# A change to a kernel

A Trainium2 kernel in raw Bass. Each change is traced through the code before it is run; then its result is given, and at the end why.

## The inputs

The reference program's inputs, by name, type and shape:

~~~text
x: float32 [4, 512, 256]
ctx_1024: float32 [4, 512, 256]
L0_xattn_ln_q_g: float32 [256]
L0_xattn_ln_q_b: float32 [256]
L0_xattn_ln_k_g: float32 [256]
L0_xattn_ln_k_b: float32 [256]
L0_xattn_ln_v_g: float32 [256]
L0_xattn_ln_v_b: float32 [256]
L0_xattn_w_q: float32 [256, 256]
L0_xattn_w_k: float32 [256, 256]
L0_xattn_w_v: float32 [256, 256]
L0_xattn_w_fc: float32 [256, 256]
L0_xattn_b_fc: float32 [256]
~~~

## The kernel

This version passes the check below.

~~~python
from contextlib import ExitStack
import concourse.bass as bass
from concourse import mybir
F32 = mybir.dt.float32
BF16 = mybir.dt.bfloat16
F32R = mybir.dt.float32r
ALU = mybir.AluOpType
ACT = mybir.ActivationFunctionType
AX = mybir.AxisListType
P = 128
B, S, DM = 4, 512, 256
HEADS, HD = 16, 16
G = 4
UNITS = HEADS // G
T = S // P
FT = DM // P
ROWS = 3 * HD
SIDE = 64
PAIRS = G // 2
MROWS = 3
TILES = T * G
QUADS = T * UNITS
LEAD = 28
LAG = 2
MT_AT = TILES - 6
SLOTS = [e for m in range(TILES * UNITS) for e in ([("max", m // TILES)] if m % TILES == MT_AT else []) + [("tile", m)]]
RING = {slot: n % 3 for n, slot in enumerate(SLOTS)}
EPS = 1e-5
SCALE = float(HD) ** -0.5
QPARTS = ((0, 0, 2), (2, 1, 1))
KPARTS = ((0, 2), (2, 1))
EARLY_OUT = {(11, 3): (0, 0), (13, 3): (0, 1), (QUADS, 0): (0, 2)}
EARLY_PAIRS = 2
DMA = 16
def build(nc, x, ctx_in, wq, wk, wv, wfc, ln_cols, b_fc, eye, out):
    with ExitStack() as stack:
        def sb(name, shape, dt=F32):
            return stack.enter_context(nc.sbuf_tensor(name, shape, dt))
        def sem(name):
            return stack.enter_context(nc.semaphore(name))
        q_rows = nc.dram_tensor("q_rows", (B, 2, 3, HD, HEADS // 2, S), F32, kind="Internal").ap()
        k_rows = nc.dram_tensor("k_rows", (B, 2, 3, HD, HEADS // 2, S), F32, kind="Internal").ap()
        unit_out = nc.dram_tensor("unit_out", (B, UNITS, G, 32, S), F32, kind="Internal").ap()
        recip_rows = nc.dram_tensor("recip_rows", (B - 1, HEADS, S), F32, kind="Internal").ap()
        ident = sb("ident", [P, P])
        ident_b = sb("ident_b", [P, P], BF16)
        w_sb = {n: sb("w_" + n, [P, FT, DM]) for n in ("q", "k", "v", "fc")}
        lnc = sb("lnc", [P, 6, FT])
        bias = sb("bias", [P, DM])
        eps = sb("eps", [P, 1])
        warm = sb("warm", [P, 1])
        heat = sb("heat", [P, S], BF16)
        xin = sb("xin", [P, B * T, DM])
        cin = sb("cin", [P, B * T, DM])
        xn = sb("xn", [P, 2, T, DM])
        stats = sb("stats", [P, 2 * T, 6])
        mv = sb("mv", [P, 2 * T, 2])
        std = sb("std", [P, 2 * T])
        newton = sb("newton", [P, 4, 2 * T])
        rstd = sb("rstd", [P, 2 * T])
        lnT = sb("lnT", [P, 3, FT, S])
        parts = sb("parts", [P, 4, 2, S], F32R)
        v_all = sb("v_all", [P, B * T, DM])
        qs = sb("qs", [P, UNITS, PAIRS, S], F32R)
        ks = sb("ks", [P, UNITS, PAIRS, S], F32R)
        neg_max = sb("neg_max", [P, 4, 2, PAIRS, T])
        m_rest = sb("m_rest", [P, 2, PAIRS * T])
        m_parts = sb("m_parts", [P, 2, 2, MROWS, PAIRS * T], BF16)
        m_rows = sb("m_rows", [MROWS * G * T, 2, P], F32R)
        v_st = sb("v_st", [P, UNITS, T, G, 32])
        zeros = sb("zeros", [P, T * G * HD])
        probs = sb("probs", [P, 4, G, S])
        o_sb = sb("o_sb", [P, 2, S])
        heads_out = cin[:, :, :].rearrange("p a b -> p (a b)").rearrange("p (h t) -> p h t", h=2)
        sums = sb("sums", [P, B - 1, S // 8])
        recips = sb("recips", [P, B - 1, S // 8])
        r_all = sb("r_all", [P, 2, B * S])
        ctxT = sb("ctxT", [P, 2, 2, S])
        ps = stack.enter_context(nc.psum_tensor("ps", [P, 8, S], F32))
        trn = [ps[:, k] for k in (0, 1, 2, 3)]
        prj = [ps[:, k] for k in (4, 5, 6, 7)]
        vps, vps_last = [ps[:, k] for k in (4, 5)], [ps[:, k] for k in (0, 6)]
        st_ps = [ps[:, k] for k in (0, 1, 7)]
        mx_ps = [ps[:, 2 + 2 * k:4 + 2 * k] for k in range(2)]
        early_mx = ps[:, 6:8]
        pv_ps = ps[:, 6]
        fc_ps = [[ps[:, k, 0:DM] for k in own] for own in ((4, 5, 2, 3), (0, 1, 7, 6))]
        mt_ps = [bank[:, 0:P // 2].bitcast(BF16)[0:MROWS * G * T, :] for bank in st_ps]
        s_x01, s_lx, s_lc, s_cst, s_wq, s_w = (sem("s_x01"), sem("s_lx"), sem("s_lc"), sem("s_cst"), sem("s_wq"),
                                               sem("s_w"))
        s_ib, s_eps = sem("s_ib"), sem("s_eps")
        s_bs, s_mv, s_sd, s_nw, s_xn = sem("s_bs"), sem("s_mv"), sem("s_sd"), sem("s_nw"), sem("s_xn")
        s_tr, s_tev, s_prj, s_vprj, s_vev = sem("s_tr"), sem("s_tev"), sem("s_prj"), sem("s_vprj"), sem("s_vev")
        s_p1, s_rest, s_xr = sem("s_p1"), sem("s_rest"), sem("s_xr")
        s_pw = [sem(f"s_pw{k}") for k in range(4)]
        s_load = [sem(f"s_load{g}") for g in range(UNITS)]
        s_mrow = [sem(f"s_mrow{g}") for g in range(UNITS)]
        s_ones, s_vones = sem("s_ones"), sem("s_vones")
        s_mx, s_red, s_mstep, s_mp, s_mt, s_mtev = (sem("s_mx"), sem("s_red"), sem("s_mstep"), sem("s_mp"),
                                                    sem("s_mt"), sem("s_mtev"))
        s_st, s_exp, s_vst, s_pv, s_oev = sem("s_st"), sem("s_exp"), sem("s_vst"), sem("s_pv"), sem("s_oev")
        s_ow = [sem(f"s_ow{k}") for k in range(2)]
        s_dh, s_ds, s_rc, s_rw, s_rr = sem("s_dh"), sem("s_ds"), sem("s_rc"), sem("s_rw"), sem("s_rr")
        s_ct, s_fc, s_fin, s_out = sem("s_ct"), sem("s_fc"), sem("s_fin"), sem("s_out")
        x_t = x.rearrange("b (t p) d -> b p t d", p=P)
        c_t = ctx_in.rearrange("b (t p) d -> b p t d", p=P)
        out_t = out.rearrange("b (t p) d -> b p t d", p=P)
        def is_zero(b):
            return isinstance(b, int) and b == 0
        def before(slot, last):
            n = SLOTS.index(slot)
            for k in range(1, len(SLOTS)):
                other = SLOTS[(n - k) % len(SLOTS)]
                if last and n >= k and other == ("max", UNITS - 1):
                    continue
                if RING[other] == RING[slot]:
                    return other, n - k < 0
        def wait_bank(eng, b, slot, last=False):
            (kind, k), wraps = before(slot, last)
            if is_zero(b) and wraps:
                return
            if kind == "tile":
                eng.wait_ge(s_exp, TILES * UNITS * (b - 1 if wraps else b) + k + 1)
            else:
                eng.wait_ge(s_mtev, UNITS * (b - 1 if wraps else b) + k + 2)
        s_zero, s_warm, s_heat = sem("s_zero"), sem("s_warm"), sem("s_heat")
        s_own = {e: sem("s_own_" + e) for e in ("sp", "dve", "pe")}
        def wait_alone(eng, name, semaphore, value):
            eng.wait_ge(semaphore, value)
            eng.sem_inc(s_own[name], 1)
        block = stack.enter_context(nc.Block())
        @block.sync
        def _(sp):
            def load_inputs(b):
                sp.dma_start(xin[:, bass.ts(b, T)], x_t[b]).then_inc(s_lx, DMA)
                sp.dma_start(cin[:, bass.ts(b, T)], c_t[b]).then_inc(s_lc, DMA)
            def write_parts(b, own=range(4)):
                for k in own:
                    wait_alone(sp, "sp", s_rest, 4 * b + k + 1)
                    if k < 2:
                        for row, part, n in QPARTS:
                            dst = q_rows[b, k % 2, row:row + n].rearrange("c d h t -> (d h) c t")
                            src = parts[:, k, part, :].bitcast(F32).unsqueeze(1).to_broadcast([P, n, S])
                            sp.dma_start(dst, src).then_inc(s_pw[k], DMA)
                    else:
                        for row, n in KPARTS:
                            dst = k_rows[b, k % 2, row:row + n].rearrange("c d h t -> (d h) c t")
                            sp.dma_start(dst, parts[:, k, 0:n, :].bitcast(F32)).then_inc(s_pw[k], DMA)
            def load_stacks(b, g):
                wait_alone(sp, "sp", s_pw[g // 2], 2 * DMA * (b + 1))
                wait_alone(sp, "sp", s_pw[2 + g // 2], 2 * DMA * (b + 1))
                for rows, dst in ((q_rows, qs), (k_rows, ks)):
                    own = rows[b, g // 2].rearrange("r d (u c i) t -> r d u c i t", u=2, i=2)
                    for i in range(2):
                        src = own[:, :, g % 2, :, i].rearrange("r d c t -> (r d) c t")
                        sp.dma_start(dst[SIDE * i:SIDE * i + ROWS, g].bitcast(F32), src).then_inc(s_load[g], DMA)
            def write_max_rows(w, slot, par):
                wait_alone(sp, "sp", s_mtev, w + 1)
                for i in range(2):
                    first = SIDE * i + ROWS
                    sp.dma_start(qs[first:first + MROWS, slot].bitcast(F32),
                                 m_rows[bass.ts(i, MROWS * PAIRS * T), par, :].bitcast(F32))\
                      .then_inc(s_mrow[slot], DMA)
            def store_unit(b, g):
                u = UNITS * b + g
                wait_alone(sp, "sp", s_oev, u + 1)
                sp.dma_start(unit_out[b, g].rearrange("j r t -> (j r) t"), o_sb[:, g % 2, :])\
                  .then_inc(s_ow[g % 2], DMA)
            def fetch_unit(b, g, last=False):
                u = UNITS * b + g
                wait_alone(sp, "sp", s_ow[g % 2], DMA * (2 * b + g // 2 + 1))
                wait_alone(sp, "sp", s_dh, DMA * u)
                wait_alone(sp, "sp", s_ds, DMA * u)
                rows = 64 * (g % 2)
                if last:
                    sp.dma_start(r_all[rows:rows + 64, g // 2, bass.ts(b, S)],
                                 unit_out[b, g, :, HD:32, :].rearrange("j r t -> r j t")).then_inc(s_ds, DMA)
                else:
                    sp.dma_start(sums[32 * g:32 * g + 32, b, :],
                                 unit_out[b, g, :, HD, :].rearrange("j (c w) -> j c w", c=8)).then_inc(s_ds, DMA)
                sp.dma_start(heads_out[rows:rows + 64, g // 2, bass.ts(b, S)],
                             unit_out[b, g, :, 0:HD, :].rearrange("j r t -> r j t"))\
                  .then_inc(s_dh, DMA)
            def write_recips(b):
                wait_alone(sp, "sp", s_rc, b + 1)
                sp.dma_start(recip_rows[b].rearrange("h (c w) -> (h c) w", c=8), recips[:, b, :])\
                  .then_inc(s_rw, DMA)
            def spread_recips(b):
                wait_alone(sp, "sp", s_rw, DMA * (b + 1))
                wait_alone(sp, "sp", s_rr, UNITS * DMA * b)
                for g in range(UNITS):
                    rows = 64 * (g % 2)
                    src = recip_rows[b, bass.ts(g, G), :].unsqueeze(0).to_broadcast([HD, G, S])
                    sp.dma_start(r_all[rows:rows + 64, g // 2, bass.ts(b, S)], src).then_inc(s_rr, DMA)
            def batch(b, first=False, last=False):
                for g in range(UNITS):
                    if g and not last:
                        wait_alone(sp, "sp", s_st, TILES * (UNITS * b + g))
                        load_stacks(b + 1, g - 1)
                    if g:
                        store_unit(b, g - 1)
                    elif not first:
                        store_unit(b - 1, UNITS - 1)
                    if not (last and g == UNITS - 1):
                        write_max_rows(UNITS * b + g + 1, (g + 1) % UNITS, (g + 1) % 2)
                    if g:
                        fetch_unit(b, g - 1, last)
                    elif not first:
                        fetch_unit(b - 1, UNITS - 1)
                    if g >= 2 and not first:
                        write_recips(b - 1) if g == 2 else spread_recips(b - 1)
                if not last:
                    wait_alone(sp, "sp", s_st, TILES * UNITS * (b + 1))
                    load_stacks(b + 1, UNITS - 1)
            sp.dma_start(xin[:, 0:2], x_t[0][:, 0:2]).then_inc(s_x01, DMA)
            sp.dma_start(xin[:, 2:T], x_t[0][:, 2:T]).then_inc(s_lx, DMA)
            sp.dma_start(ident[:, :], eye).then_inc(s_cst, DMA)
            sp.dma_start(lnc[:, :, :], ln_cols).then_inc(s_cst, DMA)
            sp.dma_start(w_sb["q"][:, :, :], wq.rearrange("(f p) n -> p f n", p=P)).then_inc(s_wq, DMA)
            sp.dma_start(cin[:, 0:T], c_t[0]).then_inc(s_lc, DMA)
            for n, w in (("k", wk), ("v", wv), ("fc", wfc)):
                sp.dma_start(w_sb[n][:, :, :], w.rearrange("(f p) n -> p f n", p=P)).then_inc(s_w, DMA)
            sp.dma_start(bias[:, :], b_fc.partition_broadcast(P)).then_inc(s_w, DMA)
            with sp.Fori(1, B) as i:
                wait_alone(sp, "sp", s_lx, DMA * i)
                wait_alone(sp, "sp", s_lc, DMA * i)
                load_inputs(i)
            write_parts(0)
            wait_alone(sp, "sp", s_ones, 2)
            load_stacks(0, 0)
            load_stacks(0, 1)
            with sp.Fori(1, B - 1) as i:
                write_parts(i)
            load_stacks(0, 2)
            write_parts(B - 1, (0, 1))
            write_max_rows(0, 0, 0)
            write_parts(B - 1, (2, 3))
            load_stacks(0, 3)
            batch(0, first=True)
            with sp.Fori(1, B - 1) as b:
                batch(b)
            batch(B - 1, last=True)
            store_unit(B - 1, UNITS - 1)
            fetch_unit(B - 1, UNITS - 1, last=True)
            with sp.Fori(0, B - 1) as b:
                for h in range(2):
                    wait_alone(sp, "sp", s_fin, T * b + 2 * h + 2)
                    sp.dma_start(out_t[b][:, bass.ts(h, 2)], xin[:, bass.ds(b * T + 2 * h, 2)])\
                      .then_inc(s_out, DMA)
            for first, n in ((0, 2), (2, 1), (3, 1)):
                wait_alone(sp, "sp", s_fin, T * (B - 1) + first + n)
                sp.dma_start(out_t[B - 1][:, first:first + n], xin[:, bass.ds((B - 1) * T + first, n)])\
                  .then_inc(s_out, DMA)
            wait_alone(sp, "sp", s_out, DMA * (2 * B + 1))
        @block.gpsimd
        def _(pool):
            for i in range(2):
                nc.gpsimd.memset(ks[SIDE * i + 32:SIDE * i + 64, :, :, :].bitcast(F32), 1.0).then_inc(s_ones, 1)
            pool.wait_ge(s_ones, 2)
            nc.gpsimd.memset(v_st[:, :, :, :, HD:32], 1.0).then_inc(s_vones, 1)
            nc.gpsimd.memset(zeros[:, :], 0.0).then_inc(s_zero, 1)
            pool.wait_ge(s_zero, 1)
            pool.wait_ge(s_w, 4 * DMA)
            def add_bias(b):
                pool.wait_ge(s_xn, 4 * b + 2)
                nc.gpsimd.tensor_tensor(xin[:, bass.ts(b, T)], xin[:, bass.ts(b, T)],
                                        bias[:, :].unsqueeze(1).to_broadcast([P, T, DM]), ALU.add)\
                  .then_inc(s_xr, 1)
            def minus_max_parts(b, g, first=False):
                w = UNITS * b + g
                pool.wait_ge(s_red, 2 * T * (w + 1))
                if not (first and g < 2):
                    pool.wait_ge(s_mt, w - 1)
                src = neg_max[:, g].rearrange("p i c t -> p i (c t)")
                mp, mr = m_parts[:, g % 2], m_rest[:, :, :]
                none = zeros[:, 0:G * T].rearrange("p (i n) -> p i n", i=2)
                nc.gpsimd.tensor_tensor(mp[:, :, 0, :], src, none, ALU.add).then_inc(s_mstep, 1)
                pool.wait_ge(s_mstep, 4 * w + 1)
                nc.gpsimd.tensor_tensor(mr, src, mp[:, :, 0, :], ALU.subtract).then_inc(s_mstep, 1)
                pool.wait_ge(s_mstep, 4 * w + 2)
                nc.gpsimd.tensor_tensor(mp[:, :, 1, :], mr, none, ALU.add).then_inc(s_mstep, 1)
                pool.wait_ge(s_mstep, 4 * w + 3)
                nc.gpsimd.tensor_tensor(mp[:, :, 2, :], mr, mp[:, :, 1, :], ALU.subtract).then_inc(s_mstep, 1)
                pool.wait_ge(s_mstep, 4 * w + 4)
                pool.sem_inc(s_mp, 1)
            def stage_values(b, g, first=False):
                w = UNITS * b + g
                if not first:
                    pool.wait_ge(s_pv, T * (w - UNITS + 1))
                nc.gpsimd.tensor_tensor(
                    v_st[:, g, :, :, 0:HD],
                    v_all[:, bass.ts(b, T), G * HD * g:G * HD * (g + 1)].rearrange("p t (j d) -> p t j d", j=G),
                    zeros[:, :].rearrange("p (t j d) -> p t j d", t=T, j=G), ALU.add).then_inc(s_vst, 1)
            def divide(b):
                pool.wait_ge(s_dh, DMA * (UNITS * b + 2))
                if b >= 2:
                    pool.wait_ge(s_fc, T * (b - 1))
                if b < B - 1:
                    pool.wait_ge(s_rr, UNITS * DMA * (b + 1))
                else:
                    pool.wait_ge(s_rc, B)
                nc.gpsimd.tensor_tensor(ctxT[:, b % 2, 0, :], heads_out[:, 0, bass.ts(b, S)],
                                        r_all[:, 0, bass.ts(b, S)], ALU.mult).then_inc(s_ct, 1)
                pool.wait_ge(s_dh, DMA * UNITS * (b + 1))
                for t in range(T):
                    if b == B - 1:
                        pool.wait_ge(s_rc, B + 1 + t)
                    nc.gpsimd.tensor_tensor(ctxT[:, b % 2, 1, bass.ts(t, P)], heads_out[:, 1, bass.ts(b * T + t, P)],
                                            r_all[:, 1, bass.ts(b * T + t, P)], ALU.mult).then_inc(s_ct, 1)
            with pool.Fori(0, B - 1) as i:
                add_bias(i)
            minus_max_parts(0, 0, first=True)
            pool.wait_ge(s_vev, 2 * (B - 1))
            stage_values(0, 0, first=True)
            add_bias(B - 1)
            for g in range(1, UNITS):
                minus_max_parts(0, g, first=True)
                stage_values(0, g, first=True)
            pool.wait_ge(s_vev, 2 * B)
            with pool.Fori(1, B - 1) as b:
                for g in range(UNITS):
                    minus_max_parts(b, g)
                    stage_values(b, g)
            for g in range(UNITS):
                minus_max_parts(B - 1, g)
                stage_values(B - 1, g)
                if g < 2:
                    divide(g)
            divide(2)
            divide(3)
        @block.scalar
        def _(act):
            def sqrt_var(b, which=(0, 1)):
                for n in which:
                    act.wait_ge(s_mv, 2 * b + n + 1)
                    nc.scalar.activation(std[:, bass.ts(n, T)], mv[:, bass.ts(n, T), 1], ACT.Sqrt,
                                         bias=eps[:, 0:1]).then_inc(s_sd, 1)
            def transposed(b, n):
                for f in range(FT):
                    k = FT * min(n, 1) + f
                    act.wait_ge(s_tr, 4 * b + k + 1)
                    nc.scalar.activation(lnT[:, n, f, :], trn[k], ACT.Identity,
                                         scale=lnc[:, 2 * n, f:f + 1], bias=lnc[:, 2 * n + 1, f:f + 1])\
                      .then_inc(s_tev, 1)
            def first_parts(b, own):
                for k in own:
                    act.wait_ge(s_prj, 4 * b + k + 1)
                    act.wait_ge(s_pw[k], 2 * DMA * b)
                    nc.scalar.activation(parts[:, k, 0, :], prj[k], ACT.Identity).then_inc(s_p1, 1)
            def values(b, k, vps):
                act.wait_ge(s_vprj, 2 * b + k + 1)
                nc.scalar.activation(v_all[:, bass.ds(b * T + 2 * k, 2)],
                                     vps[k].rearrange("p (t n) -> p t n", t=2), ACT.Identity)\
                  .then_inc(s_vev, 1)
            act.wait_ge(s_eps, 1)
            nc.scalar.activation(warm[:, :], eps[:, :], ACT.Sqrt).then_inc(s_warm, 1)
            sqrt_var(0, (0,))
            act.wait_ge(s_cst, 2 * DMA)
            transposed(0, 0)
            sqrt_var(0, (1,))
            first_parts(0, (0,))
            transposed(0, 1)
            transposed(0, 2)
            first_parts(0, (1,))
            with act.Fori(0, B - 1) as i:
                sqrt_var(i + 1)
                first_parts(i, (2, 3))
                values(i, 0, vps)
                transposed(i + 1, 0)
                values(i, 1, vps)
                transposed(i + 1, 1)
                transposed(i + 1, 2)
                first_parts(i + 1, (0, 1))
            nc.scalar.activation(warm[:, :], eps[:, :], ACT.Exp).then_inc(s_warm, 1)
            first_parts(B - 1, (2, 3))
            values(B - 1, 0, vps_last)
            def max_rows(b, slot, par, bank):
                act.wait_ge(s_mt, UNITS * b + slot + 1)
                if not (is_zero(b) and slot < 2):
                    act.wait_ge(s_mrow[(slot + 2) % UNITS], 2 * DMA * (b if slot < 2 else b + 1))
                nc.scalar.activation(m_rows[:, par, :], mt_ps[bank], ACT.Identity).then_inc(s_mtev, 1)
            def unit_output(b, g):
                u = UNITS * b + g
                act.wait_ge(s_pv, T * (u + 1))
                act.wait_ge(s_ow[g % 2], DMA * (2 * b + g // 2))
                nc.scalar.activation(o_sb[:, g % 2, :], pv_ps, ACT.Identity).then_inc(s_oev, 1)
            def tiles(b, own, last=False, first=False):
                for m in own:
                    g, s, q = m // TILES, m % TILES, m // G
                    if s == MT_AT and not (last and g == UNITS - 1):
                        if g < UNITS - 1:
                            max_rows(b, g + 1, (g + 1) % 2, RING["max", g])
                        else:
                            max_rows(b + 1, 0, 0, RING["max", g])
                    act.wait_ge(s_st, TILES * UNITS * b + m + 1)
                    if s % G == 0:
                        act.wait_ge(s_pv, QUADS * b + max(q - 3, 0 if first or q else -3))
                    nc.scalar.activation(probs[:, q % 4, s % G, :], st_ps[RING["tile", m]], ACT.Exp, scale=SCALE)\
                      .then_inc(s_exp, 1)
                    if s == 4 * LAG - 2 and not (m == s and first):
                        unit_output(b, g - 1) if g else unit_output(b - 1, UNITS - 1)
            max_rows(0, 0, 0, 1)
            values(B - 1, 1, vps_last)
            head = G * LAG
            tiles(0, range(head), first=True)
            with act.Fori(0, B - 1) as b:
                tiles(b, range(head, TILES * UNITS))
                tiles(b + 1, range(head))
            tiles(B - 1, range(head, TILES * UNITS), last=True)
            unit_output(B - 1, UNITS - 1)
        @block.vector
        def _(dve):
            def statistics(b, n):
                head = is_zero(b) and n == 0
                dve.wait_ge(s_x01, DMA) if head else dve.wait_ge((s_lx, s_lc)[n], DMA * (b + 1))
                for t in range(T):
                    if head and t == 2:
                        dve.wait_ge(s_lx, DMA)
                    row = (xin, cin)[n][:, bass.ds(b * T + t, 1), :].rearrange("p a d -> p (a d)")
                    last = nc.vector.bn_stats(stats[:, n * T + t, :], row)
                last.then_inc(s_bs, 1)
                wait_alone(dve, "dve", s_bs, 2 * b + n + 1)
                for t in range(T):
                    last = nc.vector.bn_aggr(mv[:, n * T + t, :], stats[:, n * T + t, :])
                last.then_inc(s_mv, 1)
            def inverse_std(own, done):
                y, y2, vy2, corr = (newton[:, k, own] for k in range(4))
                nc.vector.reciprocal(y, std[:, own]).then_inc(s_nw, 1)
                dve.wait_ge(s_nw, done + 1)
                nc.vector.tensor_tensor(y2, y, y, ALU.mult).then_inc(s_nw, 1)
                dve.wait_ge(s_nw, done + 2)
                nc.vector.scalar_tensor_tensor(out=vy2, in0=mv[:, own, 1], scalar=EPS, in1=y2,
                                               op0=ALU.add, op1=ALU.mult).then_inc(s_nw, 1)
                dve.wait_ge(s_nw, done + 3)
                nc.vector.tensor_scalar(corr, vy2, -0.5, 1.5, ALU.mult, ALU.add).then_inc(s_nw, 1)
                dve.wait_ge(s_nw, done + 4)
                nc.vector.tensor_tensor(rstd[:, own], y, corr, ALU.mult).then_inc(s_nw, 1)
                dve.wait_ge(s_nw, done + 5)
            def normalise(b, n):
                if not is_zero(b):
                    dve.wait_ge(s_tr, 4 * b - 2 + 2 * n)
                for t in range(T):
                    k = n * T + t
                    row = (xin, cin)[n][:, bass.ds(b * T + t, 1), :].rearrange("p a d -> p (a d)")
                    r = nc.vector.tensor_scalar(xn[:, n, t, :], row, mv[:, k, 0:1], rstd[:, k:k + 1],
                                                ALU.subtract, ALU.mult)
                    if t % 2:
                        r.then_inc(s_xn, 1)
            def rest_of(b, k):
                dve.wait_ge(s_p1, 4 * b + k + 1)
                nc.vector.tensor_tensor(parts[:, k, 1, :], prj[k], parts[:, k, 0, :].bitcast(F32), ALU.subtract)\
                  .then_inc(s_rest, 1)
            def max_pair(b, g, k, bank=None):
                t, h = k // 2, k % 2
                dve.wait_ge(s_mx, 2 * T * (UNITS * b + g) + k + 1)
                scores = mx_ps[h] if bank is None else bank
                nc.vector.tensor_reduce(neg_max[:, g, :, h, t], scores, AX.X, ALU.max,
                                        negate=True).then_inc(s_red, 1)
            nc.vector.memset(eps[:, :], EPS).then_inc(s_eps, 1)
            nc.vector.memset(heat[:, :], 0.0).then_inc(s_heat, 1)
            for n in range(2):
                statistics(0, n)
                dve.wait_ge(s_sd, n + 1)
                inverse_std(bass.ts(n, T), 5 * n)
                normalise(0, n)
            dve.wait_ge(s_cst, 2 * DMA)
            nc.vector.tensor_copy(ident_b[:, :], ident[:, :]).then_inc(s_ib, 1)
            def phase1(i, early_pairs=0):
                for n in range(2):
                    statistics(i + 1, n)
                rest_of(i, 0)
                rest_of(i, 1)
                dve.wait_ge(s_sd, 2 * i + 4)
                inverse_std(slice(0, 2 * T), 5 * i + 10)
                normalise(i + 1, 0)
                rest_of(i, 2)
                rest_of(i, 3)
                normalise(i + 1, 1)
                for k in range(early_pairs):
                    max_pair(0, 0, k, early_mx)
            with dve.Fori(0, B - 2) as i:
                phase1(i)
            phase1(B - 2, EARLY_PAIRS)
            rest_of(B - 1, 0)
            rest_of(B - 1, 1)
            for k in range(EARLY_PAIRS, 2 * T):
                max_pair(0, 0, k)
            rest_of(B - 1, 2)
            rest_of(B - 1, 3)
            def recip(b):
                dve.wait_ge(s_ds, DMA * UNITS * (b + 1))
                nc.vector.reciprocal(recips[:, b, :], sums[:, b, :]).then_inc(s_rc, 1)
            for g in range(1, UNITS):
                for k in range(2 * T):
                    max_pair(0, g, k)
            with dve.Fori(1, B) as b:
                for g in range(UNITS):
                    dve.wait_ge(s_mp, UNITS * b + g - UNITS + 1)
                    for k in range(2 * T):
                        max_pair(b, g, k)
                    if g == 2:
                        recip(b - 1)
            def recip_rows_of(half, own):
                dve.wait_ge(s_ds, DMA * (UNITS * (B - 1) + 2 * half + 2))
                nc.vector.reciprocal(r_all[:, half, own], r_all[:, half, own]).then_inc(s_rc, 1)
            def add_input(b, tiles=range(T)):
                dve.wait_ge(s_xr, b + 1)
                for t in tiles:
                    dve.wait_ge(s_fc, T * b + t + 1)
                    dst = xin[:, b * T + t, :]
                    nc.vector.tensor_tensor(dst, fc_ps[b % 2][t], dst, ALU.add)\
                      .then_inc(s_fin, 1)
            recip_rows_of(0, bass.ts(B - 1, S))
            for b in range(B - 2):
                add_input(b)
            add_input(B - 2, (0, 1))
            for t in range(T):
                recip_rows_of(1, bass.ts((B - 1) * T + t, P))
            add_input(B - 2, (2, 3))
            add_input(B - 1)
        @block.tensor
        def _(pe):
            def transposes(b, n):
                if not is_zero(b):
                    pe.wait_ge(s_tev, 6 * b - (4, 0)[n])
                for t in range(T):
                    if t % 2 == 0:
                        pe.wait_ge(s_xn, 4 * b + 2 * n + t // 2 + 1)
                    for f in range(FT):
                        last = nc.tensor.transpose(trn[FT * n + f][:, bass.ts(t, P)],
                                                   xn[:, n, t, bass.ts(f, P)], ident[:, :])
                        if t == T - 1:
                            last.then_inc(s_tr, 1)
            def projection_step(k, f):
                r = nc.tensor.matmul(prj[k], w_sb["qk"[k // 2]][:, f, bass.ts(k % 2, P)], lnT[:, k // 2, f, :],
                                     start=(f == 0), stop=(f == FT - 1))
                if f == FT - 1:
                    r.then_inc(s_prj, 1)
            def projections(b, n, halves=(0, 1)):
                pe.wait_ge(s_tev, 6 * b + 2 * n + 2)
                for k in (2 * n + half for half in halves):
                    if not is_zero(b):
                        if n == 0:
                            pe.wait_ge(s_vev, 2 * b - 1 + k)
                        else:
                            pe.wait_ge(s_rest, 4 * b)
                    for f in range(FT):
                        projection_step(k, f)
            def values_step(k, h, bank):
                for f in range(FT):
                    r = nc.tensor.matmul(bank[:, bass.ts(h, DM)], lnT[:, 2, f, bass.ts(2 * k + h, P)],
                                         w_sb["v"][:, f, :], start=(f == 0), stop=(f == FT - 1))
                if h:
                    r.then_inc(s_vprj, 1)
            def values(b, k):
                pe.wait_ge(s_tev, 6 * b + 6)
                pe.wait_ge(s_rest, 4 * b + k + 1)
                for h in range(2):
                    values_step(k, h, vps[k])
            def max_tile(b, n):
                g, t, j = n // TILES, n % TILES // G, n % G
                b, g = b + g // UNITS, g % UNITS
                if n % TILES == 0:
                    pe.wait_ge(s_load[g], 4 * DMA * (b + 1))
                if is_zero(b) and 0 < n < 2 * EARLY_PAIRS:
                    if j % 2 == 0:
                        pe.wait_ge(s_red, n // 2)
                elif j % 2 == 0 and n:
                    pe.wait_ge(s_red, (TILES * UNITS * b + n % (TILES * UNITS)) // 2 - 1 if isinstance(b, int)
                               else TILES * UNITS // 2 * b + n % (TILES * UNITS) // 2 - 1)
                bank = early_mx if is_zero(b) and n < 2 * EARLY_PAIRS else mx_ps[j // 2]
                i = 1 - j % 2
                own = slice(SIDE * i, SIDE * i + ROWS)
                r = nc.tensor.matmul(bank[:, i, :], qs[own, g, j // 2, bass.ts(t, P)], ks[own, g, j // 2, :],
                                     start=True, stop=True)
                if j % 2:
                    r.then_inc(s_mx, 1)
            def max_transpose(b, slot, par, bank):
                wait_alone(pe, "pe", s_mp, UNITS * b + slot + 1)
                nc.tensor.transpose(mt_ps[bank], m_parts[:, par].rearrange("p i c n -> p (i c n)"), ident_b[:, :])\
                  .then_inc(s_mt, 1)
            def score_tile(b, m, last=False):
                g, t, j = m // TILES, m % TILES // G, m % G
                if m % TILES == 0:
                    pe.wait_ge(s_mrow[g], 2 * DMA * (b + 1))
                wait_bank(pe, b, ("tile", m), last)
                i = j % 2
                own = slice(SIDE * i, SIDE * i + ROWS + MROWS)
                nc.tensor.matmul(st_ps[RING["tile", m]], ks[own, g, j // 2, bass.ts(t, P)], qs[own, g, j // 2, :],
                                 start=True, stop=True).then_inc(s_st, 1)
            def values_product(b, q):
                g, t = q // T, q % T
                u = UNITS * b + g
                if t == 0:
                    pe.wait_ge(s_vst, u + 1)
                    pe.wait_ge(s_oev, u)
                pe.wait_ge(s_exp, TILES * UNITS * b + G * (q + 1))
                for j in range(G):
                    last = nc.tensor.matmul(pv_ps[32 * j:32 * j + 32, :], v_st[:, g, t, j, :], probs[:, q % 4, j, :],
                                            start=(t == 0), stop=(t == T - 1), skip_group_check=True)
                last.then_inc(s_pv, 1)
            def output_tile(b, t):
                if b >= 2:
                    pe.wait_ge(s_fin, T * (b - 2) + t + 1)
                if (b, t) == (1, T - 1):
                    pe.wait_ge(s_oev, B * UNITS)
                pe.wait_ge(s_ct, (T + 1) * b + t + 2)
                for half in range(2):
                    last = nc.tensor.matmul(fc_ps[b % 2][t], ctxT[:, b % 2, half, bass.ts(t, P)],
                                            w_sb["fc"][:, half, :], start=(half == 0), stop=(half == 1))
                last.then_inc(s_fc, 1)
            def quad(b, q, last=False, first=False):
                score, bound = G * q, TILES * UNITS if last else 2 * TILES * UNITS
                for j in range(G):
                    m = score + j
                    if m % TILES == MT_AT and not (last and q // T == UNITS - 1):
                        wait_bank(pe, b, ("max", q // T))
                        if q // T < UNITS - 1:
                            max_transpose(b, q // T + 1, (q // T + 1) % 2, RING["max", q // T])
                        else:
                            max_transpose(b + 1, 0, 0, RING["max", q // T])
                    score_tile(b, m, last)
                    if m + LEAD < bound:
                        max_tile(b, m + LEAD)
                    if j == 1 and q >= LAG:
                        values_product(b, q - LAG)
                    elif j == 1 and not first:
                        values_product(b - 1, QUADS + q - LAG)
                    if last and (q, j) in EARLY_OUT:
                        pe.wait_ge(s_red, TILES * UNITS * B // 2)
                        output_tile(*EARLY_OUT[q, j])
            pe.wait_ge(s_heat, 1)
            for k in range(16):
                nc.tensor.matmul(ps[:, 7], heat[:, 0:P], heat[:, :], start=True, stop=True)
            pe.wait_ge(s_cst, 2 * DMA)
            transposes(0, 0)
            for k in range(4):
                nc.tensor.matmul(ps[:, 7], heat[:, 0:P], heat[:, :], start=True, stop=True)
            pe.wait_ge(s_wq, DMA)
            projections(0, 0, (0,))
            transposes(0, 1)
            projections(0, 0, (1,))
            pe.wait_ge(s_w, 4 * DMA)
            def phase1(i, early=False):
                projections(i, 1)
                values(i, 0)
                transposes(i + 1, 0)
                values(i, 1)
                if early:
                    pe.wait_ge(s_rest, 4 * i + 4)
                    max_tile(0, 0)
                    max_tile(0, 1)
                transposes(i + 1, 1)
                projections(i + 1, 0, (0,))
                if early:
                    max_tile(0, 2)
                    max_tile(0, 3)
                projections(i + 1, 0, (1,))
            with pe.Fori(0, B - 2) as i:
                phase1(i)
            phase1(B - 2, early=True)
            done = B - 1
            steps = [("k", k, f) for k in (2, 3) for f in range(FT)] + [("v", k, h) for k in range(2) for h in range(2)]
            pe.wait_ge(s_ones, 2)
            pe.wait_ge(s_tev, 6 * done + 6)
            pe.wait_ge(s_red, EARLY_PAIRS)
            for n in range(2 * EARLY_PAIRS, LEAD):
                if n == 2 * EARLY_PAIRS + 2:
                    pe.wait_ge(s_rest, 4 * done + 2)
                if n == TILES + 4:
                    pe.wait_ge(s_ib, 1)
                    pe.wait_ge(s_rest, 4 * B)
                    max_transpose(0, 0, 0, 1)
                max_tile(0, n)
                if n % 2 and (n < TILES or n in (TILES + 3, TILES + 5)):
                    kind, k, part = steps.pop(0)
                    if kind == "k":
                        projection_step(k, part)
                    else:
                        if (k, part) == (1, 0):
                            pe.wait_ge(s_rest, 4 * done + 3)
                        values_step(k, part, vps_last[k])
            pe.wait_ge(s_vev, 2 * B - 1)
            quad(0, 0, first=True)
            pe.wait_ge(s_vev, 2 * B)
            pe.wait_ge(s_vones, 1)
            quad(0, 1, first=True)
            with pe.Fori(0, B - 1) as b:
                for q in range(LAG, QUADS):
                    quad(b, q)
                for q in range(LAG):
                    quad(b + 1, q)
            for q in range(LAG, QUADS):
                quad(B - 1, q, last=True)
            output_tile(*EARLY_OUT[QUADS, 0])
            for q in range(QUADS - LAG, QUADS):
                values_product(B - 1, q)
            for b in range(B):
                for t in range(T):
                    if (b, t) not in EARLY_OUT.values():
                        output_tile(b, t)
def kernel(x, ctx_1024, L0_xattn_ln_q_g, L0_xattn_ln_q_b, L0_xattn_ln_k_g, L0_xattn_ln_k_b, L0_xattn_ln_v_g,
           L0_xattn_ln_v_b, L0_xattn_w_q, L0_xattn_w_k, L0_xattn_w_v, L0_xattn_w_fc, L0_xattn_b_fc):
    import numpy as np
    import concourse.bacc as bacc
    from concourse.bass_utils import run_bass_kernel_spmd
    def by_dimension(w):
        return np.ascontiguousarray(np.asarray(w).T.reshape(DM, 2, HEADS // 2, HD).transpose(0, 1, 3, 2)
                                    .reshape(DM, DM))
    vectors = (L0_xattn_ln_q_g, L0_xattn_ln_q_b, L0_xattn_ln_k_g, L0_xattn_ln_k_b, L0_xattn_ln_v_g, L0_xattn_ln_v_b)
    arrays = {
        "x": np.asarray(x),
        "context": np.asarray(ctx_1024),
        "wqT": by_dimension(L0_xattn_w_q),
        "wkT": by_dimension(L0_xattn_w_k),
        "wvT": np.ascontiguousarray(np.asarray(L0_xattn_w_v).T),
        "wfcT": np.ascontiguousarray(np.asarray(L0_xattn_w_fc).T.reshape(2, UNITS // 2, G, HD, DM)
                                     .transpose(0, 1, 3, 2, 4).reshape(DM, DM)),
        "ln_cols": np.ascontiguousarray(np.stack([np.asarray(v).reshape(FT, P) for v in vectors]).transpose(2, 0, 1)),
        "b_fc": np.asarray(L0_xattn_b_fc),
        "eye": np.eye(P, dtype=np.float32),
    }
    nc = bacc.Bacc("TRN2", target_bir_lowering=False, num_devices=1)
    args = [nc.dram_tensor(n, a.shape, mybir.dt.from_np(a.dtype), kind="ExternalInput").ap()
            for n, a in arrays.items()]
    out = nc.dram_tensor("out", (B, S, DM), F32, kind="ExternalOutput").ap()
    build(nc, *args, out)
    result = run_bass_kernel_spmd(nc, [arrays], core_ids=[0])
    return result.results[0]["out"]
~~~

## The check

Each version is built for the chip and then run in the instruction-level simulator with its race detector on. The run must end, and the outputs must be finite and agree with the reference within bounds. A version can fail by a data race, a semaphore race, a deadlock, NaN or inf, wrong values, a read of memory that it has not written, or a refusal by the build. The simulator fills memory that was never written with NaN and refuses most reads of bytes that still belong to an earlier tile. The race detector takes semaphore waits and drains, with what follows from them, as order. Queue order serves between TensorE's matmuls and transposes, except in the row-tile case below; on another engine it does not order a compute instruction's write after an earlier compute instruction's read, whatever the distance. It also counts as data races, when nothing orders them, two engines on one PSUM bank and 32-partition quadrant, reads included; two matmuls from different row tiles of one tiling mode into one bank and quadrant; and two Pool instructions in which different Q7 cores both read or both write the same 16 partitions, the cores being counted from each operand's start partition. A wait on an engine's compute instruction covers its earlier compute instructions. Most reads of SBUF or PSUM bytes last written under another tensor's name are refused, padding included.

## Change 1, to the kernel above

~~~diff
--- before.py
+++ after.py
@@ -21,7 +21,7 @@
 TILES = T * G
 QUADS = T * UNITS
 LEAD = 28
-LAG = 2
+LAG = 1
 MT_AT = TILES - 6
 SLOTS = [e for m in range(TILES * UNITS) for e in ([("max", m // TILES)] if m % TILES == MT_AT else []) + [("tile", m)]]
 RING = {slot: n % 3 for n, slot in enumerate(SLOTS)}
~~~

### Trace

1. One hunk: `LAG = 2` becomes `LAG = 1`. With TILES = 16, UNITS = 4, QUADS = 16 and G = 4, its uses are:
   - ACT's `if s == 4 * LAG - 2` (6 becomes 2) and `head = G * LAG` (8 becomes 4).
   - PE's `q >= LAG`, `values_product(b, q - LAG)`, `values_product(b - 1, QUADS + q - LAG)`, `range(LAG, QUADS)`, `range(LAG)` and `range(QUADS - LAG, QUADS)`.
   - These touch the st_ps banks 0, 1, 7, the mx_ps banks 2-5, pv_ps bank 6, the probs slots, and s_st, s_exp, s_mx, s_red, s_pv, s_oev.

2. ACT coverage. `tiles(0, range(head), first=True)` runs m = 0..3. The loop trip b = 0 runs `range(head, TILES * UNITS)`, m = 4..63, then tiles(1, 0..3). A middle trip b = 1 does 4..63 of batch 1, then 0..3 of batch 2. The last call covers 4..63 of batch 3. Each tile is handled exactly once, so s_exp ends at 256 and ACT itself is consistent.

3. Does ACT's earlier `unit_output` deadlock? For g = 1 it stands after exp of m = 18 and waits `s_pv >= T * (u + 1)` = 4. PE issues values_product(b, 3) in quad 4 at j = 1, and that needs `s_exp >= 16`, i.e. tiles 0..15. Those precede m = 18 on ACT. At m = 2 of batch 0, `not (m == s and first)` skips it. For the next batch, values_product(b, 15) is issued in quad(b+1, 0) and needs s_exp of 64(b+1), already reached. No cycle.

4. Is values_product(0, 0) too early in quad(0, 1)? It needs `s_vst >= 1`, `s_exp >= 4` and bank 6 free of vps_last[1]. `pe.wait_ge(s_vev, 2 * B)` and `pe.wait_ge(s_vones, 1)` stand just before quad(0, 1). The early_mx use of bank 6 is covered by `pe.wait_ge(s_red, EARLY_PAIRS)`. Closed by those waits.

5. PE coverage. The prologue is written out by hand: `quad(0, 0, first=True)` and `quad(0, 1, first=True)`. Then, in `pe.Fori(0, B - 1)`, `for q in range(LAG, QUADS): quad(b, q)` now starts at q = 1. At b = 0 this issues quad(0, 1) a second time, then quads 2..15, then quad(1, 0). Trip b = 1 starts at quad(1, 1), which was not issued before. The last batch runs quads 1..15. So exactly one quad is duplicated, quad(0, 1).

6. What do its score tiles touch? RING of tile 4 is 4 % 3 = 1, so `st_ps[1]`, bank 1. The first issue raises s_st to 5, and ACT's exp of m = 4 waits `s_st >= TILES * UNITS * b + m + 1` = 5, then reads bank 1. The second issue calls wait_bank for ("tile", 4), whose ring predecessor is tile 1, so it waits s_exp >= 2.

7. Could an intervening wait order the second write after ACT's read of tile 4? That needs s_exp >= 5. Between the two issues of tile 4, PE meets:
   - wait_bank for tiles 5, 6, 7: s_exp >= 3, 4, 5, the last because tile 7's predecessor is tile 4.
   - values_product(0, 0): s_exp >= 4.
   The tile 7 wait is on s_exp >= 5, so step 6's suspicion closes for tile 4: its read is complete before tile 7's first write.

8. Tile 5 next: bank `st_ps[2]` = bank 7, with the read finished at s_exp >= 6. Before its second write PE has waited at most for 5 (tile 7). The second tile 4 waits 2, and the second tile 5 waits 3. The max_tile calls between wait on s_red, which DVE raises from s_mx without any ACT exp, and at n = 32 also on s_load[2], which SP's loads raise without any ACT exp. Nothing gives 6. So PE's rewrite of bank 7 and ACT's exp of tile 5 are unordered, all four quadrants. The second tile 6 (bank 0, needing 7) waits 4, and values_product(0, 0) again waits 4. The second tile 7 (bank 1) waits 5 and needs 8. Both are open too.

9. The duplicated max tiles. n = 32, 33 write mx_ps[0] and raise s_mx to 17. The first n = 34 waits `s_red >= 16`. The second n = 32 waits 15, while DVE's reduce of pair 16 finishes at 17. PE has waited at most 16, so bank 2/3 writes race DVE's `tensor_reduce`. The second n = 32 is issued right after the second tile 4, even before the second tile 5. The Trainium skill says two engines on one bank and quadrant collide, reads included, and TensorE queue order gives no order against DVE or ACT.

10. Other effects. s_st, s_mx and s_pv become 4, 2 and 1 too high from here, so later consumers are released early: ACT can exp a stale bank and DVE can reduce the wrong pair. Values would be wrong later. The extra increments only loosen waits, each semaphore still has its single producing engine, and no wait lacks its count. So neither a hang nor a semaphore race comes first.

11. Weighing. The unordered PE rewrite of the mx_ps[0] banks against DVE's reduce of pair 16, then bank 7 against ACT's exp of tile 5, occur in the first loop trip on every schedule as missing order. Wrong values follow from the shifted counts but later. The forecast is a data race, a PSUM bank conflict.

Verdict before the run: it fails with a data race (chance of passing: 2 in 100).

### Result

The version failed with a data race.

~~~text
PsumBankConflict: PSUM bank conflict (core 0): PE WRITE(ps) and the earlier PE WRITE(ps) both use PSUM bank 1, partitions 0-31, and nothing orders them: the earlier instruction is PE instruction #196 and engine PE is only synchronized with PE instructions through #186. PSUM collision: two Tensor Engine matmuls from different row tiles (stationary operands at SBUF partitions 64 and 0, tiling mode 64x128) write the same PSUM bank quadrant (partitions 0-127 and 0-127) without ordering. The PE array runs different row tiles of one tiling mode concurrently; on trn2 this is NRT error 1004 (PSUM_COLLISION) at 4 or more fp32 columns per matmul and silently wrong sums at 1-2 columns.
Prior Instruction I-2577 :  PE Matmult wait:S[s_exp]>=5 out=[dt.float32@ps_set+512:[[4096, 128], [1, 512]]] in=[dt.float32r@qs_set+262656:[[4096, 51], [1, 512]], dt.float32r@ks_set+262784:[[4096, 51], [1, 128]]] start_tensor_calc=True stop_tensor_calc=True tile_size=(64, 128) tile_position=(64, 0)  update:S[s_st]++1
Current Instruction I-2589 :  PE Matmult wait:S[s_exp]>=R[PE_tmp_2586] out=[dt.float32@ps_set+512:[[4096, 128], [1, 512]]] in=[dt.float32r@qs_set:[[4096, 51], [1, 512]], dt.float32r@ks_set+128:[[4096, 51], [1, 128]]] start_tensor_calc=True stop_tensor_calc=True tile_size=(64, 128) tile_position=(0, 0)  update:S[s_st]++1
~~~

## Trying a fix

Step 5 found it: `quad(0, 1, first=True)` is issued again by the loop. In the message, I-2577 is tile 7 of the first issue (row tile 64, `s_exp` 5). I-2589 is the repeated tile 4 (row tile 0), whose register wait works out at 2; both write bank 1.

~~~diff
--- before.py
+++ after.py
@@ -685,5 +685,4 @@
             pe.wait_ge(s_vev, 2 * B)
             pe.wait_ge(s_vones, 1)
-            quad(0, 1, first=True)
             with pe.Fori(0, B - 1) as b:
                 for q in range(LAG, QUADS):
~~~

PE issues quad 0 before the loop and quads 1 to 15 inside it, so every tile and semaphore count occurs once. The `s_vev` and `s_vones` waits still precede the first values product. ACT's `head` of 4 matches, and its output copy at `s == 2` follows a product issued after tile `16g + 1`, so no cycle appears. The remaining risk is an order that only the longer lag supplied; none shows in the recount. Chance of passing: 91 in 100.

The patched version passed the check.

The pass bears out the cure: each quad is now issued once, with `LAG = 1` kept and no wait added; the waits inside the repeated quad go with it. It gives up none of the change. The untested other place is the loops: starting them at 2, and ending the next batch's `range(LAG)` at 2, would keep the written-out `quad(0, 1, first=True)`. The run does not show every other lag safe, and the patched version was not run on a chip.

## Why change 1 failed

The PSUM page of the Trainium skill gives the rule: different row tiles of one tiling mode must not write one bank and quadrant unordered, and software has to supply the order. `wait_bank` supplies it only if the quads run in sequence, since it takes the bank's last user from `SLOTS`. With `LAG = 2` the loop began where the prologue ended. The page gives error 1004 for such tiles when they overlap; that this pair overlaps in time is not shown.

The trace in hindsight. Step 5 decided it, and it holds: exactly one quad is duplicated. Step 7 is right that ACT's read of tile 4 is complete, but that does not clear the second write of tile 4: the last user of its bank is the first tile 7, whose exp brings `s_exp` to 8, and the second tile 4 waits for 2. No step compared the row tiles of the two TensorE writes, which is the pair reported. Step 11 is therefore false in putting the "mx_ps[0] banks against DVE's reduce of pair 16" first, since the second tile 4 is issued before that.

The recounts of steps 8 and 9 hold: waits of at most 5 against needs of 6, 7 and 8, and 16 against 17. Those races follow from the code but were not reported. The patched version lacks them, and step 10's surplus of 4, 2 and 1 as well.

To carry over. When a pipeline-depth constant changes, list the iterations of any hand-unrolled prologue against the loop's new start. For a repeated or skipped iteration, compare each bank's actual last user, row tile included, with the one its wait assumes.
